# Edge one-hot stage: bf16 digits, with the word and first-digit weighing moved from the vector engine to Pool after the first steps

A Trainium2 kernel in raw Bass, reviewed for correctness before it was run.

## The reference

~~~python
import numpy as np
import jax
import jax.numpy as jnp
def _softmax(x, axis=-1):
    return jax.nn.softmax(x, axis=axis)
def _gelu(x):
    return jax.nn.gelu(x, approximate=True)
def _silu(x):
    return jax.nn.silu(x)
def _sigmoid(x):
    return jax.nn.sigmoid(x)
def _layernorm(x, axis=-1, eps=1e-05):
    m = jnp.mean(x, axis=axis, keepdims=True)
    v = jnp.var(x, axis=axis, keepdims=True)
    return (x - m) / jnp.sqrt(v + eps)
def _scatter_add(tgt, idx, src, axis=0):
    return tgt.at[idx].add(src)
def _segment_sum(src, seg, n):
    return jax.ops.segment_sum(src, seg, n)
kernel_name = 'mk_gnn_ffn_d1_gnn_r8_99539a'
def setup_inputs(seed: int=0):
    np.random.seed(seed)
    _w = jnp.asarray
    def _rec_inputs():
        import jax
        import jax.numpy as jnp
        _gk = jax.random.key(seed)
        x = -0.0002117 + 1 * jax.random.normal(jax.random.fold_in(_gk, 1), (12500, 256), jnp.float32)
        src = jax.random.randint(jax.random.fold_in(_gk, 2), (200000,), 0, 12500, jnp.int32)
        dst = jax.random.randint(jax.random.fold_in(_gk, 3), (200000,), 0, 12500, jnp.int32)
        _o = jnp.argsort(dst, stable=True)
        src = src[_o]
        dst = dst[_o]
        return (x, src, dst)
    x, src, dst = _rec_inputs()
    def _L0_gnn_setup():
        import jax, jax.numpy as jnp
        import numpy as np
        N_NODES = 12500
        N_EDGES = 400000
        IN_FEATS = 256
        OUT_FEATS = 256
        key = jax.random.key(seed)
        k1, k2, k3, k4 = jax.random.split(key, 4)
        x = jax.random.normal(k1, (N_NODES, IN_FEATS), dtype=jnp.float32)
        edge_index = jax.random.randint(k2, (2, N_EDGES), 0, N_NODES, dtype=jnp.int64)
        bound = 1.0 / np.sqrt(2 * IN_FEATS)
        W = jax.random.uniform(k3, (OUT_FEATS, 2 * IN_FEATS), minval=-bound, maxval=bound, dtype=jnp.float32)
        b = jax.random.uniform(k4, (OUT_FEATS,), minval=-bound, maxval=bound, dtype=jnp.float32)
        return {'x': x, 'edge_index': edge_index, 'W': W, 'b': b}
    _L0_gnn_all = _L0_gnn_setup()
    _L0_gnn_in = {k: v for k, v in _L0_gnn_all.items() if k in ('W', 'b')}
    del _L0_gnn_all
    def _L0_ffn_setup():
        import jax, jax.numpy as jnp
        import numpy as np
        NUM_EXPERTS = 8
        TOP_K = 2
        B, S, D = (8, 1024, 256)
        def _moe(tokens, router_w, w1, b1, w2, b2):
            N = tokens.shape[0]
            E = router_w.shape[0]
            logits = tokens.astype(jnp.float32) @ router_w.astype(jnp.float32).T
            probs = jax.nn.softmax(logits, axis=-1)
            rw, re = jax.lax.top_k(probs, TOP_K)
            if TOP_K > 1:
                rw = rw / jnp.maximum(rw.sum(-1, keepdims=True), 1e-12)
            rw = rw.astype(tokens.dtype)
            combine = jnp.zeros((N, E), tokens.dtype).at[jnp.arange(N)[:, None], re].set(rw)
            out = tokens
            for e in range(E):
                h = jax.nn.gelu(tokens @ w1[e] + b1[e], approximate=False)
                y = h @ w2[e] + b2[e]
                out = out + combine[:, e:e + 1] * y
            return out
        key = jax.random.key(seed)
        ks = jax.random.split(key, 4)
        scale = 1.0 / np.sqrt(D).astype(np.float32)
        return {'input_embeddings': jax.random.normal(ks[0], (B, S, D), jnp.float32), 'router_w': jax.random.normal(ks[1], (NUM_EXPERTS, D), jnp.float32) * scale, 'w1': jax.random.normal(ks[2], (NUM_EXPERTS, D, D), jnp.float32) * scale, 'b1': jnp.zeros((NUM_EXPERTS, D), jnp.float32), 'w2': jax.random.normal(ks[3], (NUM_EXPERTS, D, D), jnp.float32) * scale, 'b2': jnp.zeros((NUM_EXPERTS, D), jnp.float32)}
    _L0_ffn_all = _L0_ffn_setup()
    _L0_ffn_in = {k: v for k, v in _L0_ffn_all.items() if k in ('router_w', 'w1', 'b1', 'w2', 'b2')}
    del _L0_ffn_all
    return {'x': x, 'src': src, 'dst': dst, 'L0_gnn_W': _L0_gnn_in['W'], 'L0_gnn_b': _L0_gnn_in['b'], 'L0_ffn_router_w': _L0_ffn_in['router_w'], 'L0_ffn_w1': _L0_ffn_in['w1'], 'L0_ffn_b1': _L0_ffn_in['b1'], 'L0_ffn_w2': _L0_ffn_in['w2'], 'L0_ffn_b2': _L0_ffn_in['b2']}
def reference(x, src, dst, L0_gnn_W, L0_gnn_b, L0_ffn_router_w, L0_ffn_w1, L0_ffn_b1, L0_ffn_w2, L0_ffn_b2):
    import jax
    import jax.numpy as jnp
    def _L0_gnn_ref(x, edge_index, W, b):
        import jax, jax.numpy as jnp
        import numpy as np
        N_NODES = 12500
        N_EDGES = 400000
        IN_FEATS = 256
        OUT_FEATS = 256
        dst, src = (edge_index[0], edge_index[1])
        agg = jnp.zeros_like(x).at[dst].set(x[src])
        h = jnp.concatenate((x, agg), axis=-1)
        return h @ W.T + b
    def _L0_ffn_ref(input_embeddings, router_w, w1, b1, w2, b2):
        import jax, jax.numpy as jnp
        import numpy as np
        NUM_EXPERTS = 8
        TOP_K = 2
        B, S, D = (8, 1024, 256)
        def _moe(tokens, router_w, w1, b1, w2, b2):
            N = tokens.shape[0]
            E = router_w.shape[0]
            logits = tokens.astype(jnp.float32) @ router_w.astype(jnp.float32).T
            probs = jax.nn.softmax(logits, axis=-1)
            rw, re = jax.lax.top_k(probs, TOP_K)
            if TOP_K > 1:
                rw = rw / jnp.maximum(rw.sum(-1, keepdims=True), 1e-12)
            rw = rw.astype(tokens.dtype)
            combine = jnp.zeros((N, E), tokens.dtype).at[jnp.arange(N)[:, None], re].set(rw)
            out = tokens
            for e in range(E):
                h = jax.nn.gelu(tokens @ w1[e] + b1[e], approximate=False)
                y = h @ w2[e] + b2[e]
                out = out + combine[:, e:e + 1] * y
            return out
        b, s, d = input_embeddings.shape
        tokens = input_embeddings.reshape(b * s, d)
        return _moe(tokens, router_w, w1, b1, w2, b2).reshape(b, s, d)
    edge_index = jnp.stack([src, dst])
    x = x + _L0_gnn_ref(_layernorm(x, axis=-1), edge_index, L0_gnn_W, L0_gnn_b)
    x = x + _L0_ffn_ref(_layernorm(x, axis=-1)[None], L0_ffn_router_w, L0_ffn_w1, L0_ffn_b1, L0_ffn_w2, L0_ffn_b2)[0]
    return x
_drawn_inputs = setup_inputs
def setup_inputs(seed=0):
    import zlib
    import numpy as np
    out = dict(_drawn_inputs(seed))
    spreads = {'L0_ffn_b1': (0.0, 0.349), 'L0_ffn_b2': (0.0, 0.1)}
    factors = {}
    for name, (base, spread) in spreads.items():
        noise = np.random.default_rng([zlib.crc32(name.encode()), seed]).standard_normal(out[name].shape)
        drawn = base * np.exp(spread * noise) if base else spread * noise
        out[name] = jnp.asarray(drawn.astype(out[name].dtype))
    for name, factor in factors.items():
        out[name] = (out[name] * factor).astype(out[name].dtype)
    return out
~~~

## The kernel before

This version passed the check below.

Parts that the change does not touch are left out, as marked.

~~~python
import concourse.bass as bass
from concourse import mybir
from concourse.alu_op_type import AluOpType as ALU
from contextlib import ExitStack
P = 128
N = 12500
D = 256
E = 8
EDGES = 200000
T = (N + P - 1) // P
TAIL = N - (T - 1) * P
NP = T * P
CH = 125
NCH = EDGES // CH
GC = 32
NG = NCH // GC
BITS = 7
EXP0 = 16
POW0 = 4 * 6 + 1
KEPT = 70
LATE = 4
ND = NG // 2
LAG = 2
IB = ND - LAG
PA = ND + 1
WD = 8
ONE8 = 0x38
KP, KR = 100, 4
H1, H2 = 7, 14
TP = H1 * H2
assert TP >= T
KEY = 16384
B = 7
NB = T // B
G = E * (E - 1) // 2
NT = (N + G * (P - 1)) // P
AHEAD = 4
NW = (NT + AHEAD - 1) // AHEAD
EBITS = 3
ROW = D + 4
PADID = NP - 1
DEPTH = 8
BLK = 9
PAIRS = T // 2
LBANK = [2, 3, 6, 7]
TBANK = [0, 1, 4, 5]
PBANK = [4, 5, 0, 1, 6, 7]
RG = 28
ROUTED = [(n, min(RG, T - n)) for n in range(0, T, RG)]
PIECES = [(n, B) for n in range(0, T - B, B)] + [(91, 4), (95, 3)]
TURNED = [(n, t, min(2, first + more - t)) for n, (first, more) in enumerate(PIECES) for t in range(first, first + more, 2)]
OB = 7
SCALE = 64.0
EPS = 1e-5
# ... lines 55 to 58 left out
class Count:
    def __init__(self, eng, sem):
        self.eng, self.sem, self.base, self.n = eng, sem, 0, 0
    def start(self, base):
        self.base, self.n = base, 0
    def done(self, instruction):
        instruction.then_inc(self.sem, 1)
        self.n += 1
    def settle(self):
        self.eng.wait_ge(self.sem, self.base + self.n)
def gnn_moe(nc, x, src_cols, edge_rows, wg, bg, rw, w1, b1, w2, b2, out):
    f32, f16, bf16, i32, u16, u8, f8 = (mybir.dt.float32, mybir.dt.float16, mybir.dt.bfloat16, mybir.dt.int32, mybir.dt.uint16,
                               mybir.dt.uint8, mybir.dt.float8e4)
    ACT = mybir.ActivationFunctionType
    AX = mybir.AxisListType
    ds = bass.ds
    SIZE = {f32: 4, i32: 4, f16: 2, bf16: 2, u16: 2}
    agg_rows = nc.dram_tensor("agg_rows", [NP + P, D], f32).ap()
    tok_rows = nc.dram_tensor("tok_rows", [NP, ROW], f32).ap()
    key_rows = nc.dram_tensor("key_rows", [NCH, 2 * CH], i32).ap()
    ctx = ExitStack()
    with ctx:
        def sb(name, shape, dt):
            return ctx.enter_context(nc.sbuf_tensor(name, shape, dt))
        def sem(name):
            return ctx.enter_context(nc.semaphore(name))
# ... lines 85 to 130 left out
        class Arena:
            def __init__(self, base, size):
                self.at, self.base, self.size = 0, base, size
            def take(self, shape, dt):
                n = SIZE[dt]
                for s in shape[1:]:
                    n *= s
                a = self.base[0:shape[0], self.at:self.at + n].bitcast(dt)
                self.at += (n + 31) // 32 * 32
                assert self.at <= self.size, self.at
# ... lines 141 to 145 left out
        xs = Arena(big, T * D * 4).take([P, T, D], f32)
        one = Arena(arena, arena_bytes)
        block_of = one.take([CH, NCH], u16)
        word_of = one.take([CH, NCH], u16)
        byte_of = one.take([CH, NCH], u16)
        hi1 = one.take([CH, NCH], u16)
        hi2 = one.take([CH, NCH], u16)
        prep = Arena(arena, arena_bytes)
        prep.at = one.at
        src_rows = prep.take([P, NCH], i32)
        srcs = src_rows[0:CH, :].bitcast(u16).rearrange("p (n q) -> p n q", q=2)[:, :, 0]
        node = prep.take([CH, NCH], u16)
        part = prep.take([CH, NCH], u16)
        odd = prep.take([CH, NCH], u16)
        oh_lo = one.take([CH, 2 * GC, WD, WD], u16)
        oh_lo8 = oh_lo.rearrange("p c a w -> p (c a w)").bitcast(f8).rearrange("p (c n) -> p c n", n=P)
        oh_word = one.take([CH, 2 * GC, WD], bf16)
        oh_block = one.take([CH, 2 * GC, WD, 2], bf16)
        oh_hi = one.take([CH, GC, TP, 2], bf16)
        oh_1 = one.take([CH, GC, H1, 2], bf16)
        oh_2 = one.take([CH, GC, H2, 2], bf16)
        weigh = one.take([CH, GC, H1, 2], bf16)
        iota = one.take([P, P, 2], bf16)
        digit = one.take([CH, 2, 3, 2 * GC, 2], u16)
        iota8 = one.take([P, WD], bf16)
        xn = one.take([P, 2, 2, D], f32)
        rowh = one.take([P, 2, 2 * D], f16)
        rowl = one.take([P, 2, 2 * D], f16)
        xh = one.take([P, 2, 2 * D], f16)
        xl = one.take([P, 2, 2 * D], f16)
        pb = one.take([P, 2, 2 * D], f32)
        wst = one.take([P, 2, 2 * D], f32)
        wgf = wst.rearrange("p k d -> p (k d)")
        onesh = one.take([P, P], f16)
        brow = one.take([P, D], f16)
        bpart = xn[0:1, 0, :, :].rearrange("p a d -> p (a d)").bitcast(f16)[:, 0:3 * D].rearrange("p (n d) -> p n d", d=D)
        brest = pb[0:1, 0, 0:D]
        late = Arena(big, T * D * 4)
        late.at = KEPT * D * 4
        vbuf = late.take([P, NG, T], f32)
        two = Arena(arena, arena_bytes)
        t32 = Arena(arena, arena_bytes).take([P, 2, B, D], f32)
        er = two.take([P, 2, B, 2 * CH], i32)
        found = two.take([P, B, CH], f32)
        wm = two.take([P, B], f32)
# ... lines 191 to 210 left out
        part_i = three.take([G, 2, T], i32)
        base = three.take([64, T], bf16)
        gcol = three.take([G, 4], f32)
        gcol_i = three.take([G, 2], i32)
# ... lines 215 to 236 left out
        ob = four.take([P, DEPTH, D], f32)
        bank = [ctx.enter_context(nc.psum_tensor(f"bank{i}", [P, 512], f32)) for i in range(8)]
        s_src, s_small, s_wg = sem("s_src"), sem("s_small"), sem("s_wg")
        wgs_ready, s_edges, keys_ready, s_keys = sem("wgs_ready"), sem("s_edges"), sem("keys_ready"), sem("s_keys")
        s_x = [sem(f"s_x{i}") for i in range(KEPT // (2 * B))]
        s_late = [sem(f"s_late{i}") for i in range((T - KEPT) // LATE)]
        s_wst = [sem("s_wst0"), sem("s_wst1")]
        w_prep = sem("w_prep")
        zeroed, iota_ready, consts_ready = sem("zeroed"), sem("iota_ready"), sem("consts_ready")
        pool_done, vec_done, act_done = sem("pool_done"), sem("vec_done"), sem("act_done")
        self_taken = sem("self_taken")
        std_ready, ln_ready, var_ready = sem("std_ready"), sem("ln_ready"), sem("var_ready")
        onehots_ready, onehots_used = sem("onehots_ready"), sem("onehots_used")
        xn_ready, xt_ready, xh_ready, xl_ready = sem("xn_ready"), sem("xt_ready"), sem("xh_ready"), sem("xl_ready")
        rowh_ready, rowl_ready, w_high = sem("rowh_ready"), sem("rowl_ready"), sem("w_high")
        g_ready, self_added, agg_copied = sem("g_ready"), sem("self_added"), sem("agg_copied")
        brow_zeroed, bparts_ready, s_brows = sem("brow_zeroed"), sem("bparts_ready"), sem("s_brows")
        agg_stored = [sem("agg_stored0"), sem("agg_stored1")]
        s_brow = sem("s_brow")
        cid_ready, scaled = sem("cid_ready"), sem("scaled")
        tables_ready, linear_high = sem("tables_ready"), sem("linear_high")
        groups_begun, digits_ready, digits_used = sem("groups_begun"), sem("digits_ready"), sem("digits_used")
        er_full = [sem("er_full0"), sem("er_full1")]
        er_used, gat_ready = sem("er_used"), sem("gat_ready")
        consts3_ready = sem("consts3_ready")
        s_b2, b2_scaled = sem("s_b2"), sem("b2_scaled")
        pg_full = [sem("pg_full0"), sem("pg_full1")]
        pg_used = sem("pg_used")
        t_ready, tt_ready, ttc_ready, lg_ready = sem("t_ready"), sem("tt_ready"), sem("ttc_ready"), sem("lg_ready")
        ttl_ready, rw_ready = sem("ttl_ready"), sem("rw_ready")
        rows_stored = [sem("rows_stored0"), sem("rows_stored1")]
        m2_ready, lexp_ready = sem("m2_ready"), sem("lexp_ready")
        meta_ready, meta_stored = sem("meta_ready"), sem("meta_stored")
        hot_ready, counts_ready, nt_ready, start_ready = (sem("hot_ready"), sem("counts_ready"), sem("nt_ready"),
                                                          sem("start_ready"))
        ends_ready, spread_ready, place_ready, tabp_ready, tab_ready = (
            sem("ends_ready"), sem("spread_ready"), sem("place_ready"), sem("tabp_ready"), sem("tab_ready"))
        on_ready, on_used, gidx_ready = sem("on_ready"), sem("on_used"), sem("gidx_ready")
        onhi_ready, onval_ready = sem("onhi_ready"), sem("onval_ready")
        xg_full = [sem(f"xg_full{i}") for i in range(DEPTH)]
        xd_ready, xth_ready, xtl_ready, h_ready, gelu_ready, hh_ready, hl_ready, y_ready = (
            sem(n) for n in ("xd_ready", "xth_ready", "xtl_ready", "h_ready", "gelu_ready", "hh_ready", "hl_ready",
                             "y_ready"))
# ... lines 280 to 318 left out
        def load_experts(eng, known, i, u):
            k = u // AHEAD
            if u % AHEAD == 0 and u < NT:
                known[k] = word(eng, i * (DEPTH // AHEAD) + k)
        def experts_of(known, u):
# ... lines 324 to 326 left out
        def _(sp):
# ... lines 328 to 336 left out
            sp.wait_ge(s_src, 16)
            sp.dma_start(bgs[:, :], bg.rearrange("(a d) -> a d", a=1).broadcast_to([P, D])).then_inc(s_small, 16)
            load_x(0)
            sp.dma_start(wgf, wg).then_inc(s_wg, 16)
# ... lines 341 to 389 left out
            sp.dma_start(b2t.rearrange("p e d -> p (e d)"),
                         b2.rearrange("(a e) d -> a (e d)", a=1).broadcast_to([P, E * D])).then_inc(s_b2, 16)
            for n, (first, more) in enumerate(PIECES):
                sp.wait_ge(t_ready, first + more)
# ... lines 394 to 400 left out
        def _(pool):
            did = Count(pool, pool_done)
            gp = nc.gpsimd
            gp.iota(iota, [[1, P], [0, 2]], 0, 0, allow_small_or_imprecise_dtypes=True).then_inc(iota_ready, 1)
            gp.iota(iota8, [[1, WD]], 0, 0, allow_small_or_imprecise_dtypes=True).then_inc(iota_ready, 1)
            gp.memset(brow, 0.0).then_inc(brow_zeroed, 1)
            for j in range(GC):
                gp.memset(weigh.rearrange("p (g c) h q -> p g c h q", g=2)[:, :, j // 2, :, j % 2],
                          2.0 ** (BITS * j + EXP0 - 127)).then_inc(iota_ready, 1)
            gp.memset(onesh, 1.0).then_inc(consts_ready, 1)
            did.done(gp.iota(pow2[:, :].bitcast(f32), [[4, NG]], POW0, 0, allow_small_or_imprecise_dtypes=True))
            gp.memset(eps[:, :], EPS).then_inc(iota_ready, 1)
            did.done(gp.memset(minus1[:, :], -1.0))
            gp.iota(nid[:, :], [[P, T]], 0, 1, allow_small_or_imprecise_dtypes=True).then_inc(consts_ready, 1)
            did.done(gp.memset(ident[:, :], 0.0))
            did.done(gp.memset(identh[:, :], 0.0))
# ... lines 417 to 420 left out
            for m, v in ((ident, 1.0), (identh, 1.0), (nidenth, -1.0), (idents, SCALE)):
                gp.affine_select(out=m[:, :], in_=m[:, :], compare_op=ALU.not_equal, fill=v, base=0,
                                 pattern=[[-1, P]], channel_multiplier=1).then_inc(consts_ready, 1)
            gp.iota(kcode, [[KEY, CH]], KEY, 0).then_inc(consts3_ready, 1)
            def early_norm(p, k):
                of = ds(2 * p, 2)
                pool.wait_ge(std_ready, p + 1)
                first, rest = inv[:, 0, :], inv[:, 1, :]
                did.done(gp.tensor_tensor(first, stdb[:, k, :], minus1[:, :], ALU.pow))
# ... lines 430 to 441 left out
            gp.memset(qr[0:32, :], float(P)).then_inc(consts3_ready, 1)
            gp.iota(iota2[:, :, :], [[1, P], [0, 2]], 0, 0, allow_small_or_imprecise_dtypes=True).then_inc(consts3_ready, 1)
            gp.iota(tval[:, :], [[1, T]], 0, 0, allow_small_or_imprecise_dtypes=True).then_inc(consts3_ready, 1)
            did.done(gp.memset(identg[:, :, :], 0.0))
            gp.iota(jrow[:, :], [[1, NT]], 0, 0, allow_small_or_imprecise_dtypes=True).then_inc(consts3_ready, 1)
            gp.iota(pone[:, :], [[1, 1]], 1, 1, allow_small_or_imprecise_dtypes=True).then_inc(consts3_ready, 1)
            did.done(gp.memset(steps[:, 0:1], 0.0))
            did.done(gp.memset(steps[:, 1:2], 1.0))
            gp.iota(rank, [[-1, E]], E, 0, allow_small_or_imprecise_dtypes=True).then_inc(consts3_ready, 1)
            did.settle()
            gp.affine_select(out=tri, in_=tri, compare_op=ALU.is_gt, fill=0.0, base=0,
                             pattern=[[1, P]], channel_multiplier=-1).then_inc(consts3_ready, 1)
            def low_rows(p, k):
                pool.wait_ge(rowh_ready, p + 1)
                gp.tensor_tensor(rowl[:, k, :], xn[:, k, :, :].rearrange("p a d -> p (a d)"), rowh[:, k, :],
                                 ALU.subtract).then_inc(rowl_ready, 1)
            early_norm(0, 0)
            pool.wait_ge(linear_high, 2)
            pool.wait_ge(s_small, 48)
            did.done(gp.tensor_scalar(brest, bgs[0:1, 0:D], SCALE, None, ALU.mult))
            did.settle()
# ... lines 463 to 466 left out
            gp.tensor_tensor(bpart[:, 2, :], brest, bpart[:, 1, :], ALU.subtract).then_inc(bparts_ready, 1)
            early_norm(1, 1)
            pool.wait_ge(s_wg, 16)
            did.done(gp.tensor_scalar(wgf, wgf, SCALE, None, ALU.mult))
            did.settle()
            gp.tensor_tensor(wgs[:, 1, :, :].rearrange("p a b -> p (a b)"), wgf,
                             wgs[:, 0, :, :].rearrange("p a b -> p (a b)"), ALU.subtract).then_inc(wgs_ready, 1)
            low_rows(0, 0)
            early_norm(2, 0)
            low_rows(1, 1)
            pool.wait_ge(s_edges, 64)
            for q in range(4):
                dst = keys[q].rearrange("p (r c) -> p r c", r=KR)[:, :, CH:2 * CH]
                last = gp.tensor_tensor(dst, dst, kcode[0:KP, :].unsqueeze(1).broadcast_to([KP, KR, CH]), ALU.add)
            last.then_inc(keys_ready, 1)
            early_norm(3, 1)
            low_rows(2, 0)
            for first in (0, 32):
                did.done(gp.affine_select(out=identg[:, :, :], in_=identg[:, :, :], compare_op=ALU.not_equal, fill=1.0,
                                          base=-first, pattern=[[-1, G], [0, 2]], channel_multiplier=1))
                did.settle()
            g = -1
            for a in range(E - 1):
                g += E - 1 - a
                change = float(a + 3 - E) if a < E - 2 else 0.0
                for r, v in ((0, 1.0 if a < E - 2 else 0.0), (1, change)):
                    did.done(gp.affine_select(out=steps[:, r:r + 1], in_=steps[:, r:r + 1], compare_op=ALU.not_equal,
                                              fill=v, base=-g, pattern=[[0, 1]], channel_multiplier=1))
                did.settle()
            pool.sem_inc(consts3_ready, 1)
            for p in range(4, PA):
                early_norm(p, p % 2)
                if p <= ND - 1:
                    low_rows(p - 1, (p - 1) % 2)
            pool.wait_ge(s_keys, 64)
            pool.wait_ge(cid_ready, 1)
            for b in range(NB):
                if b >= 2:
                    pool.wait_ge(er_used, b - 1)
                for s in range(B):
                    t = b * B + s
                    gp.indirect_dma_start(er[:, b % 2, s, :], None, key_rows,
                                          bass.IndirectOffsetOnAxis(cid[:, t:t + 1], 0)).then_inc(er_full[b % 2], 16)
            pool.wait_ge(agg_stored[0], 16 * (T // 4 + 1))
            pool.wait_ge(agg_stored[1], 16 * (T // 4))
            pool.wait_ge(s_brow, 16)
            for n, (first, more) in enumerate(PIECES):
                pool.wait_ge(gat_ready, (first + more - 1) // B + 1)
                if n >= 2:
                    pool.wait_ge(pg_used, n - 1)
                for s in range(more):
                    t = first + s
                    gp.indirect_dma_start(pg[:, n % 2, s, :], None, agg_rows,
                                          bass.IndirectOffsetOnAxis(gat[:, t:t + 1], 0)).then_inc(pg_full[n % 2], 16)
            def gather_tile(j):
                gp.indirect_dma_start(xg[:, j % DEPTH, :], None, tok_rows,
                                      bass.IndirectOffsetOnAxis(gidx[:, j:j + 1], 0)).then_inc(xg_full[j % DEPTH], 16)
            for k in range(2):
                pool.wait_ge(rows_stored[k], 16 * len(PIECES[k::2]))
            pool.wait_ge(gidx_ready, 1)
            pool.wait_ge(meta_stored, 16)
            for j in range(DEPTH):
                gather_tile(j)
            for j in range(NT):
                pool.wait_ge(o_ready, j + 1)
                gp.indirect_dma_start(out, bass.IndirectOffsetOnAxis(gidx[:, j:j + 1], 0), ob[:, j % DEPTH, :], None,
                                      bounds_check=N - 1, oob_is_err=False).then_inc(out_stored[j % DEPTH], 16)
# ... lines 534 to 536 left out
        def _(act):
            sc = nc.scalar
            def take_groups(d):
                act.wait_ge(onehots_used, 2 * d + 2)
                sums = bank[4][:, 0:2 * TP].bitcast(u16).rearrange("p (g t h) -> p g t h", g=2, h=2)
                for h in range(2):
                    g = 2 * d + h
# ... lines 544 to 564 left out
            def deviation(p, k):
                act.wait_ge(var_ready, p - PA + 1)
                sc.activation(stdb[:, k, :], mvb[:, k, :, 1], ACT.Sqrt, bias=eps[:, :]).then_inc(std_ready, 1)
            def take_self(i, k):
# ... lines 569 to 599 left out
            def take_digits(d, k):
                if not isinstance(d, int) or d >= 2:
                    act.wait_ge(digits_used, d - 1)
                for n, table in enumerate((word_of, byte_of, block_of)):
                    last = sc.activation(digit[:, k, n, :, :], table[:, ds(2 * GC * d, 2 * GC)].unsqueeze(2)
                                         .broadcast_to([CH, 2 * GC, 2]), ACT.Copy)
                last.then_inc(digits_ready, 1)
            def act_pair(d, k, groups=True, ws=None, e=None):
                known = isinstance(d, int)
                i = d - LAG
                ahead = groups and (not known or d + 2 < PA)
                if ahead:
                    adid.start(before_pairs + 3 * d)
                    adid.done(sums(d + 2, k))
                if not groups and (not known or d + 1 < T // 2):
                    deviation(d + 1, 1 - k)
                if groups and (not known or d + 2 < ND):
                    take_digits(d + 2, k)
                if groups:
                    take_groups(d)
                if not known or 0 <= i + 1 < T // 2:
                    take_high(i + 1, 1 - k, known and i + 1 < 2)
                if ahead:
                    adid.settle()
                if not known or d < T // 2:
                    act.wait_ge(ln_ready, d + 1)
                if ahead:
                    means(k)
                    adid.settle()
                if known and d == 0:
                    act.wait_ge(s_brows, 48)
                if not known or d < T // 2:
                    normalise(d, k)
                if not known or d < ND - 1:
                    high_rows(d, k)
                if ahead:
# ... lines 636 to 638 left out
                if not known or i >= 0:
                    take_products(i, k, known and i < 2)
                if groups and (not known or i >= 0):
                    take_self(i, k)
# ... lines 643 to 693 left out
            for n, (first, more) in enumerate(PIECES):
                if n == 2:
                    act.wait_ge(s_b2, 16)
                    flat = b2t.rearrange("p e d -> p (e d)")
                    sc.activation(flat, flat, ACT.Copy, scale=SCALE).then_inc(b2_scaled, 1)
                act.wait_ge(var_ready, T // 2 - PA + n + 1)
                sc.activation(std[:, first:first + more], mv[:, first:first + more, 1], ACT.Sqrt,
                              bias=eps[:, :]).then_inc(std_ready, 1)
# ... lines 702 to 974 left out
        def _(dve):
            ve = nc.vector
            did = Count(dve, vec_done)
            def step(instruction):
                did.done(instruction)
                did.settle()
            dve.wait_ge(s_src, 16)
            step(ve.tensor_copy(node, srcs))
            ve.tensor_scalar(word_of, node, 1, WD - 1, ALU.logical_shift_right, ALU.bitwise_and)
            did.done(ve.tensor_scalar(odd, node, 1, None, ALU.bitwise_and))
            did.done(ve.tensor_scalar(part, node, BITS, None, ALU.logical_shift_right))
            ve.tensor_scalar(block_of, node, 4, WD - 1, ALU.logical_shift_right, ALU.bitwise_and)
            dve.wait_ge(vec_done, did.n - 1)
            ve.tensor_scalar(byte_of, odd, float(255 * ONE8), float(ONE8), ALU.mult, ALU.add).then_inc(tables_ready, 1)
            did.settle()
            step(ve.tensor_scalar(hi1, part, 1.0 / H2, -0.48, ALU.mult, ALU.add))
            did.done(ve.scalar_tensor_tensor(hi2, hi1, -float(H2), part, ALU.mult, ALU.add))
            def statistics(p, k):
                for h in range(2):
                    last = ve.bn_stats(bst3[:, 2 * k + h, :], xs[:, ds(2 * p + h, 1), :].rearrange("p a d -> p (a d)"))
                did.done(last)
            def variance(k):
                for h in range(2):
                    last = ve.bn_aggr(mvb[:, k, h, :], bst3[:, 2 * k + h, :])
                last.then_inc(var_ready, 1)
            def layer_norm(p, k):
                of = ds(2 * p, 2)
                dve.wait_ge(std_ready, p + 1)
                step(ve.reciprocal(rstd[:, of], stdb[:, k, :]))
                ve.scalar_tensor_tensor(nmr[:, of], mvb[:, k, :, 0], -1.0, rstd[:, of], ALU.mult, ALU.mult
                                        ).then_inc(ln_ready, 1)
            def pairs(table, d):
                return table[:, ds(2 * d * GC, 2 * GC)].rearrange("p (c q) -> p c q", q=2).unsqueeze(2)
            def digit_of(k, n):
                return digit[:, k, n, :, :].unsqueeze(2).broadcast_to([CH, 2 * GC, WD // 2, 2])
            words_split = oh_word.rearrange("p c (w q) -> p c w q", q=2)
            def eq_words(d, k):
                dve.wait_ge(digits_ready, d + 1)
                did.done(ve.tensor_tensor(words_split, iota8[0:CH, :].rearrange("p (w q) -> p w q", q=2).unsqueeze(1)
                                          .broadcast_to([CH, 2 * GC, WD // 2, 2]), digit_of(k, 0), ALU.is_equal))
            def eq_blocks(k):
                ve.tensor_tensor(oh_block, iota[0:CH, 0:WD, :].unsqueeze(1).broadcast_to([CH, 2 * GC, WD, 2]),
                                 digit[:, k, 2, :, :].unsqueeze(2).broadcast_to([CH, 2 * GC, WD, 2]), ALU.is_equal)
            def word_bytes(k):
                ve.tensor_tensor(words_split, words_split, digit_of(k, 1), ALU.mult).then_inc(digits_used, 1)
            def low_onehots(h):
                of = slice(h * GC, (h + 1) * GC)
                shape = [CH, GC, WD, WD // 2, 2]
                return ve.tensor_tensor(oh_lo[:, of, :, :].rearrange("p c a (w q) -> p c a w q", q=2),
                                        words_split[:, of, :, :].unsqueeze(2).broadcast_to(shape),
                                        oh_block[:, of, :, :].unsqueeze(3).broadcast_to(shape), ALU.mult)
            def first_high(d):
                did.done(ve.tensor_tensor(oh_1, iota[0:CH, 0:H1, :].unsqueeze(1).broadcast_to([CH, GC, H1, 2]),
                                          pairs(hi1, d).broadcast_to([CH, GC, H1, 2]), ALU.is_equal))
            def second_high(d):
                ve.tensor_tensor(oh_2, iota[0:CH, 0:H2, :].unsqueeze(1).broadcast_to([CH, GC, H2, 2]),
                                 pairs(hi2, d).broadcast_to([CH, GC, H2, 2]), ALU.is_equal)
            def weigh_high():
                did.done(ve.tensor_tensor(oh_1, oh_1, weigh, ALU.mult))
            def high_products():
                shape = [CH, GC, H1, H2, 2]
                ve.tensor_tensor(oh_hi.rearrange("p c (a b) q -> p c a b q", a=H1), oh_2.unsqueeze(2).broadcast_to(shape),
                                 oh_1.unsqueeze(3).broadcast_to(shape), ALU.mult).then_inc(onehots_ready, 1)
            def add_self(i, k):
                dve.wait_ge(g_ready, i + 1)
                xp = xs[:, ds(2 * i, 2), :].rearrange("p a d -> p (a d)")
                ve.scalar_tensor_tensor(xp, bank[2 + k][:, :], 1.0 / SCALE, xp, ALU.mult, ALU.add
                                        ).then_inc(self_added, 1)
            def low_pair(i, k):
                dve.wait_ge(xh_ready, i + 1)
                dve.wait_ge(g_ready, i - 1)
                ve.tensor_tensor(xl[:, k, :], bank[k][:, :], xh[:, k, :], ALU.subtract).then_inc(xl_ready, 1)
            def low_weight(m, k, ws, e):
                dve.wait_ge(w_high, m + 1)
                for c in range(2):
                    high, low = (ws[n][c][:, ds(e, 1), :].rearrange("p e f -> p (e f)") for n in range(2))
                    last = ve.scalar_tensor_tensor(low, wst[:, k, c * D:(c + 1) * D], SCALE, high, ALU.mult, ALU.subtract)
                last.then_inc(w_prep, 1)
            latest = latest_found[:, :]
            def edge_step(d, k, base):
                known = isinstance(d, int)
                more = not known or d < ND - 1
                did.start(base)
                high_products()
                if more:
                    did.settle()
                    eq_words(d + 1, 1 - k)
                    eq_blocks(1 - k)
                    dve.wait_ge(onehots_ready, d + 1)
                    first_high(d + 1)
                    dve.wait_ge(vec_done, base + 1)
                    word_bytes(1 - k)
                    second_high(d + 1)
                    did.settle()
                    weigh_high()
                    dve.wait_ge(digits_used, d + 2)
                    dve.wait_ge(onehots_used, 2 * d + 1)
                    low_onehots(0)
                    dve.wait_ge(onehots_used, 2 * d + 2)
                    dve.wait_ge(vec_done, base + 3)
                    did.done(low_onehots(1))
                else:
                    dve.wait_ge(scaled, ND - 1)
                    left = NG - 2
                    while left % 2 == 0:
                        left //= 2
                        step(ve.tensor_tensor(vbuf[:, 0:left, :], vbuf[:, 0:left, :], vbuf[:, left:2 * left, :], ALU.max))
                    step(ve.tensor_tensor(latest, vbuf[:, 0, :], vbuf[:, 1, :], ALU.max))
                    for g in range(2, left):
                        step(ve.tensor_tensor(latest, latest, vbuf[:, g, :], ALU.max))
            dve.wait_ge(iota_ready, 3 + GC)
            first_high(0)
            did.settle()
            second_high(0)
            weigh_high()
            eq_words(0, 0)
            eq_blocks(0)
            did.settle()
            word_bytes(0)
            dve.wait_ge(digits_used, 1)
            low_onehots(0)
            did.done(low_onehots(1))
            per = 4
            for d in range(4):
                edge_step(d, d % 2, did.base + did.n)
            before = did.base + did.n - 4 * per
            with dve.Fori(2, ND // 2) as j:
                for k in range(2):
                    edge_step(2 * j + k, k, before + per * (2 * j + k))
            edge_step(ND - 1, (ND - 1) % 2, before + per * (ND - 1))
            for c in range(len(s_x)):
                dve.wait_ge(s_x[c], 16)
            def node_step(d):
                for c in range(len(s_late)):
                    if 2 * (d + 1) == KEPT + c * LATE:
                        dve.wait_ge(s_late[c], 16 if c < len(s_late) - 1 else 32)
                if d + 1 < T // 2:
                    statistics(d + 1, (d + 1) % 2)
                    did.settle()
                    variance((d + 1) % 2)
                if ND - 1 <= d - LAG < T // 2:
                    low_pair(d - LAG, d % 2)
                if d - LAG - 1 >= IB:
                    add_self(d - LAG - 1, (d - LAG - 1) % 2)
                m = d - ND - 1
                if 0 <= m < 2 * E:
                    low_weight(m, m % 2, (w1s, w2s)[m // E], m % E)
                if PA <= d < T // 2:
                    layer_norm(d, d % 2)
            dve.wait_ge(consts_ready, 7)
            dve.wait_ge(consts3_ready, 10)
            dve.wait_ge(scaled, ND)
            did.settle()
            for g in (NG - 2, NG - 1):
# ... lines 1129 to 1138 left out
            ve.memset(xs[:, T - 1, :], 0.0).then_inc(zeroed, 1)
            steps_left = list(range(ND, T // 2 + LAG + 1))
            for d in steps_left[:2]:
                node_step(d)
            for b in range(NB):
                of = slice(b * B, (b + 1) * B)
                dve.wait_ge(er_full[b % 2], 16 * B * (b // 2 + 1))
                for s in range(B):
                    t = b * B + s
                    last = ve.scalar_tensor_tensor(found[:, s, :], er[:, b % 2, s, 0:CH], nid[:, t:t + 1],
                                                   er[:, b % 2, s, CH:2 * CH], ALU.is_equal, ALU.mult)
                    if s == B // 2:
                        for d in steps_left[2 * b + 2:2 * b + 3]:
# ... lines 1152 to 1155 left out
                ve.tensor_copy(wmi, wm)
                step(ve.tensor_scalar(wabs, wm, 0.0, float(NP), ALU.is_equal, ALU.mult))
                step(ve.tensor_scalar(wmi, wmi, KEY - 1, None, ALU.bitwise_and))
                ve.tensor_tensor(gat[:, of], wmi, wabs, ALU.add).then_inc(gat_ready, 1)
                for d in steps_left[2 * b + 3:2 * b + 4]:
                    node_step(d)
            def route(c):
# ... lines 1163 to 1165 left out
                def wide(a):
                    return a[:, of].unsqueeze(2).broadcast_to([P, n, E])
                rk = rank.unsqueeze(1).broadcast_to([P, n, E])
                logit = bank[LBANK[c]][:, 0:n * E].rearrange("p (t e) -> p t e", e=E)
                lg, oh = lgc[:, 0:n, :], ohc[:, 0:n, :]
                a, b, u, v, w = (x[:, 0:n] for x in (av, bv, uu, vv, ww))
                step(ve.tensor_reduce(mx[:, of], logit, AX.X, ALU.max))
                step(ve.tensor_tensor(lg, logit, wide(mx), ALU.subtract))
                step(ve.scalar_tensor_tensor(oh, lg, 0.0, rk, ALU.is_equal, ALU.mult))
                step(ve.tensor_reduce(q1[:, of], oh, AX.X, ALU.max))
                step(ve.tensor_tensor(oh, rk, wide(q1), ALU.is_equal))
                step(ve.scalar_tensor_tensor(lg, oh, -1e30, lg, ALU.mult, ALU.add))
                step(ve.tensor_reduce(m2[:, of], lg, AX.X, ALU.max))
                step(ve.tensor_tensor(oh, lg, wide(m2), ALU.is_equal))
                step(ve.tensor_tensor(oh, oh, rk, ALU.mult))
                step(ve.tensor_reduce(q2[:, of], oh, AX.X, ALU.max))
# ... lines 1182 to 1189 left out
                step(ve.scalar_tensor_tensor(pidp[:, of], u, 0.5, w, ALU.mult, ALU.add))
                ve.tensor_tensor(hot[:, pairs_of, :, :], iota2[:, 1:G + 1, :].unsqueeze(1).broadcast_to([P, n // 2, G, 2]),
                                 pidp[:, of].rearrange("p (t q) -> p t q", q=2).unsqueeze(2).broadcast_to([P, n // 2, G, 2]),
                                 ALU.is_equal).then_inc(hot_ready, 1)
            def low_turned(upto):
                while low_turned.done < upto:
# ... lines 1196 to 1235 left out
            ve.memset(zeros, 0.0)
            ve.memset(base, 0.0)
            ve.memset(codes, 0.0)
            for n in range(AHEAD):
# ... lines 1240 to 1362 left out
def kernel(x, src, dst, L0_gnn_W, L0_gnn_b, L0_ffn_router_w, L0_ffn_w1, L0_ffn_b1, L0_ffn_w2, L0_ffn_b2):
# ... lines 1364 to 1383 left out
    args = [nc.dram_tensor(k, v.shape, mb.dt.from_np(v.dtype), kind="ExternalInput").ap() for k, v in arrays.items()]
    out = nc.dram_tensor("out", (N, D), mb.dt.float32, kind="ExternalOutput").ap()
# ... lines 1386 to 1388 left out
~~~

## The change

The edge loop is bound by the vector engine, so two of its multiplies per step are handed to Pool: weighing the word one-hots by their byte code, and weighing `oh_1` by `weigh`. The first steps keep both on the vector engine while Pool is busy with setup; from step 4 on Pool does them between its layer-norm duties. Four semaphores, `words_equal`, `words_weighed`, `first_equal` and `first_weighed`, carry the hand-over, and `digits_used` moves to the first low one-hot product. The digit tables become bf16 so that both operands of each product share one dtype.

~~~diff
--- before.py
+++ after.py
@@ -165,9 +165,9 @@
         oh_1 = one.take([CH, GC, H1, 2], bf16)
         oh_2 = one.take([CH, GC, H2, 2], bf16)
         weigh = one.take([CH, GC, H1, 2], bf16)
         iota = one.take([P, P, 2], bf16)
-        digit = one.take([CH, 2, 3, 2 * GC, 2], u16)
+        digit = one.take([CH, 2, 3, 2 * GC, 2], bf16)
         iota8 = one.take([P, WD], bf16)
         xn = one.take([P, 2, 2, D], f32)
         rowh = one.take([P, 2, 2 * D], f16)
         rowl = one.take([P, 2, 2 * D], f16)
@@ -254,8 +254,10 @@
         agg_stored = [sem("agg_stored0"), sem("agg_stored1")]
         s_brow = sem("s_brow")
         cid_ready, scaled = sem("cid_ready"), sem("scaled")
         tables_ready, linear_high = sem("tables_ready"), sem("linear_high")
+        words_equal, words_weighed = sem("words_equal"), sem("words_weighed")
+        first_equal, first_weighed = sem("first_equal"), sem("first_weighed")
         groups_begun, digits_ready, digits_used = sem("groups_begun"), sem("digits_ready"), sem("digits_used")
         er_full = [sem("er_full0"), sem("er_full1")]
         er_used, gat_ready = sem("er_used"), sem("gat_ready")
         consts3_ready = sem("consts3_ready")
@@ -493,12 +495,21 @@
                     did.done(gp.affine_select(out=steps[:, r:r + 1], in_=steps[:, r:r + 1], compare_op=ALU.not_equal,
                                               fill=v, base=-g, pattern=[[0, 1]], channel_multiplier=1))
                 did.settle()
             pool.sem_inc(consts3_ready, 1)
-            for p in range(4, PA):
-                early_norm(p, p % 2)
-                if p <= ND - 1:
-                    low_rows(p - 1, (p - 1) % 2)
+            early_norm(4, 0)
+            low_rows(3, 1)
+            for d in range(4, ND):
+                if d + 1 < ND:
+                    pool.wait_ge(words_equal, d + 2)
+                    gp.tensor_tensor(oh_word.rearrange("p c (w q) -> p c w q", q=2), oh_word.rearrange("p c (w q) -> p c w q", q=2),
+                                     digit[:, (d + 1) % 2, 1, :, :].unsqueeze(2).broadcast_to([CH, 2 * GC, WD // 2, 2]),
+                                     ALU.mult).then_inc(words_weighed, 1)
+                    pool.wait_ge(first_equal, d + 2)
+                    gp.tensor_tensor(oh_1, oh_1, weigh, ALU.mult).then_inc(first_weighed, 1)
+                early_norm(d + 1, (d + 1) % 2)
+                if d <= ND - 2:
+                    low_rows(d, d % 2)
             pool.wait_ge(s_keys, 64)
             pool.wait_ge(cid_ready, 1)
             for b in range(NB):
                 if b >= 2:
@@ -1009,29 +1020,30 @@
                 return digit[:, k, n, :, :].unsqueeze(2).broadcast_to([CH, 2 * GC, WD // 2, 2])
             words_split = oh_word.rearrange("p c (w q) -> p c w q", q=2)
             def eq_words(d, k):
                 dve.wait_ge(digits_ready, d + 1)
-                did.done(ve.tensor_tensor(words_split, iota8[0:CH, :].rearrange("p (w q) -> p w q", q=2).unsqueeze(1)
-                                          .broadcast_to([CH, 2 * GC, WD // 2, 2]), digit_of(k, 0), ALU.is_equal))
+                ve.tensor_tensor(words_split, iota8[0:CH, :].rearrange("p (w q) -> p w q", q=2).unsqueeze(1)
+                                 .broadcast_to([CH, 2 * GC, WD // 2, 2]), digit_of(k, 0), ALU.is_equal
+                                 ).then_inc(words_equal, 1)
             def eq_blocks(k):
                 ve.tensor_tensor(oh_block, iota[0:CH, 0:WD, :].unsqueeze(1).broadcast_to([CH, 2 * GC, WD, 2]),
                                  digit[:, k, 2, :, :].unsqueeze(2).broadcast_to([CH, 2 * GC, WD, 2]), ALU.is_equal)
             def word_bytes(k):
-                ve.tensor_tensor(words_split, words_split, digit_of(k, 1), ALU.mult).then_inc(digits_used, 1)
+                ve.tensor_tensor(words_split, words_split, digit_of(k, 1), ALU.mult).then_inc(words_weighed, 1)
             def low_onehots(h):
                 of = slice(h * GC, (h + 1) * GC)
                 shape = [CH, GC, WD, WD // 2, 2]
                 return ve.tensor_tensor(oh_lo[:, of, :, :].rearrange("p c a (w q) -> p c a w q", q=2),
                                         words_split[:, of, :, :].unsqueeze(2).broadcast_to(shape),
                                         oh_block[:, of, :, :].unsqueeze(3).broadcast_to(shape), ALU.mult)
             def first_high(d):
-                did.done(ve.tensor_tensor(oh_1, iota[0:CH, 0:H1, :].unsqueeze(1).broadcast_to([CH, GC, H1, 2]),
-                                          pairs(hi1, d).broadcast_to([CH, GC, H1, 2]), ALU.is_equal))
+                ve.tensor_tensor(oh_1, iota[0:CH, 0:H1, :].unsqueeze(1).broadcast_to([CH, GC, H1, 2]),
+                                 pairs(hi1, d).broadcast_to([CH, GC, H1, 2]), ALU.is_equal).then_inc(first_equal, 1)
             def second_high(d):
                 ve.tensor_tensor(oh_2, iota[0:CH, 0:H2, :].unsqueeze(1).broadcast_to([CH, GC, H2, 2]),
                                  pairs(hi2, d).broadcast_to([CH, GC, H2, 2]), ALU.is_equal)
             def weigh_high():
-                did.done(ve.tensor_tensor(oh_1, oh_1, weigh, ALU.mult))
+                ve.tensor_tensor(oh_1, oh_1, weigh, ALU.mult).then_inc(first_weighed, 1)
             def high_products():
                 shape = [CH, GC, H1, H2, 2]
                 ve.tensor_tensor(oh_hi.rearrange("p c (a b) q -> p c a b q", a=H1), oh_2.unsqueeze(2).broadcast_to(shape),
                                  oh_1.unsqueeze(3).broadcast_to(shape), ALU.mult).then_inc(onehots_ready, 1)
@@ -1061,19 +1073,21 @@
                     eq_words(d + 1, 1 - k)
                     eq_blocks(1 - k)
                     dve.wait_ge(onehots_ready, d + 1)
                     first_high(d + 1)
-                    dve.wait_ge(vec_done, base + 1)
-                    word_bytes(1 - k)
+                    if known and d < 4:
+                        dve.wait_ge(words_equal, d + 2)
+                        word_bytes(1 - k)
                     second_high(d + 1)
-                    did.settle()
-                    weigh_high()
-                    dve.wait_ge(digits_used, d + 2)
+                    if known and d < 4:
+                        dve.wait_ge(first_equal, d + 2)
+                        weigh_high()
+                    dve.wait_ge(words_weighed, d + 2)
                     dve.wait_ge(onehots_used, 2 * d + 1)
-                    low_onehots(0)
+                    low_onehots(0).then_inc(digits_used, 1)
                     dve.wait_ge(onehots_used, 2 * d + 2)
-                    dve.wait_ge(vec_done, base + 3)
                     did.done(low_onehots(1))
+                    dve.wait_ge(first_weighed, d + 2)
                 else:
                     dve.wait_ge(scaled, ND - 1)
                     left = NG - 2
                     while left % 2 == 0:
@@ -1082,20 +1096,22 @@
                     step(ve.tensor_tensor(latest, vbuf[:, 0, :], vbuf[:, 1, :], ALU.max))
                     for g in range(2, left):
                         step(ve.tensor_tensor(latest, latest, vbuf[:, g, :], ALU.max))
             dve.wait_ge(iota_ready, 3 + GC)
+            did.settle()
             first_high(0)
-            did.settle()
             second_high(0)
+            dve.wait_ge(first_equal, 1)
             weigh_high()
             eq_words(0, 0)
             eq_blocks(0)
-            did.settle()
+            dve.wait_ge(words_equal, 1)
             word_bytes(0)
-            dve.wait_ge(digits_used, 1)
-            low_onehots(0)
+            dve.wait_ge(words_weighed, 1)
+            dve.wait_ge(first_weighed, 1)
+            low_onehots(0).then_inc(digits_used, 1)
             did.done(low_onehots(1))
-            per = 4
+            per = 1
             for d in range(4):
                 edge_step(d, d % 2, did.base + did.n)
             before = did.base + did.n - 4 * per
             with dve.Fori(2, ND // 2) as j:
~~~

## The check

The check is the build for the chip, then a run in the instruction-level simulator with its race detector on. The run must end, and the outputs must be finite and agree with the reference within bounds. The ways it can end:

A. it passes
B. a data race: two accesses to the same memory (SBUF, PSUM or DRAM) that nothing orders, a PSUM bank conflict among them
C. a semaphore race: a wait that different increments can meet, or an increment or clear that is not ordered with a wait and can change what the wait sees
D. deadlock or hang: instructions wait on each other for ever, whether the build finds the cycle, the simulator stops, or the run times out
E. NaN or inf turns up in an output or on the way
F. wrong values: finite, but they differ from the reference by more than the check allows
G. a read of memory that was never written or still holds another tile's data, or an access out of bounds
H. the build refuses the kernel: no space, an operand or instruction that the hardware rules do not allow, or a check of the builder such as low-precision accumulation
I. the chip stops the program with an error

## The review, before the run

**Numerics.** `digit` holds 0..7 and byte codes 56 or 255·56+56 = 14336 = 1.75·2^13. All are exact in bf16, and the products with 0/1 are exact too. The tile size is unchanged, since u16 and bf16 are both 2 bytes.

**Counts.**
- `words_equal` and `first_equal` reach d+2 in step d. Pool's unrolled waits run over d = 4..23, as `Fori(2, 12)` does.
- The vector engine raises `words_weighed` and `first_weighed` to 5 (one in the prologue, d = 0..3). Pool raises them from 6.
- Pool's first increment follows `words_equal >= 6`, which the vector engine reaches only after its own waits for 5, so the mixed writers are ordered.
- `per = 1` matches the single `did.done(low_onehots(1))`. Step 24 starts at `before + 24`.
- `early_norm` still covers 4..25 and `low_rows` 3..23, in the old order.

**`digit`.** ACT rewrites slot d%2 after `digits_used >= d-1`. That count now comes from `low_onehots(0)` of step d-3, which waited for Pool's product. This is safe.

**`oh_word`, `oh_1`.** Pool's in-place products wait for `words_equal` and `first_equal`. `low_onehots(0)` waits for `words_weighed`, and the next `high_products` follows `first_weighed, d + 2`. Both are safe.

**Deadlock.** Pool's product for step e needs digits from `act_pair(e-2)`, PE groups e-2, `early_norm(e-1)` and `low_rows(e-2)`. All look back, and no cycle shows in the visible code.

**`oh_block`, the least trusted place.** `eq_blocks(1 - k)` writes it with no increment, and `low_onehots(0)` reads it.
- In the old code `word_bytes`, on the vector engine after `eq_blocks`, raised `digits_used`. The wait `digits_used, d + 2` therefore proved `eq_blocks` finished.
- For d < 4 `word_bytes` still does this through `words_weighed`.
- For d >= 4 `words_weighed` comes from Pool, which waited only for `words_equal`. That increment sits on `eq_words`, the instruction before `eq_blocks`.
- The remaining waits are `onehots_ready, d + 1` (`high_products(d)`, earlier) and `onehots_used, 2 * d + 1` (PE work on step d). Neither depends on `eq_blocks(d+1)`.
- At d = 4 the reader passes on `words_weighed >= 6` and `onehots_used >= 9`, and neither implies that `oh_block` has landed.

**`oh_2`, the same gap.** `second_high(d + 1)` has no increment.
- Formerly `weigh_high` followed it, and `vec_done, base + 3` covered both before the next `high_products`.
- Now the closing `first_weighed, d + 2` comes from Pool after `first_equal`, raised by `first_high`, which precedes `second_high`.
- `low_onehots(0)` raises `digits_used`, which the vector engine no longer waits for. `did.settle()` in the next step comes after `high_products`.
- So from d = 4 `high_products(d+1)` reads `oh_2` with no completion wait.

**Does program order suffice?** The Trainium skill, "VectorE: DVE Perf Modes", says the drain between vector instructions does not make a same-engine read after a write safe without a semaphore. It also records that one intervening vector instruction removed the stale read in the measured cases, and here two instructions stand between each pair.

The kernel's own habit is strict, however. `dve.wait_ge(vec_done, did.n - 1)` guards `odd` across two intervening instructions, and the old `vec_done, base + 1` guarded `oh_word` across `eq_blocks` and `first_high`. Even the write after a read on `oh_1` has `onehots_ready, d + 1`. Distance was never relied on in the visible code that passed, so a detector that asks for a semaphore will object. The simulated values may still be right, because the instructions execute in order.

Chances: A 0.09, B 0.83, C 0.02, D 0.03, E 0.00, F 0.01, G 0.01, H 0.01, I 0.00.

Forecast: B

## The result

The version failed with a data race.

~~~text
RaceCondition: Single-core race (core 0)
READ(arena) without proper synchronization with prior op WRITE(arena) which is DVE instruction #55, but this READ is only synchronized with DVE instructions through #54.
Prior Instruction I-22116 : DVE TensorTensor out=[dt.bfloat16@arena_set+12608:[[35328, 125], [1, 1024]]] in=[dt.bfloat16@arena_set+21696:[[35328, 125], [0, 64], [1, 16]], dt.bfloat16@arena_set+22592:[[35328, 125], [2, 64], [0, 8], [1, 2]]] op=AluOpType.is_equal 
Current Instruction I-22144 : DVE TensorTensor wait:S[onehots_used]>=R[DVE_tmp_22141] out=[dt.uint16@arena_set+8000:[[35328, 125], [1, 2048]]] in=[dt.bfloat16@arena_set+12096:[[35328, 125], [8, 32], [0, 8], [1, 8]], dt.bfloat16@arena_set+12608:[[35328, 125], [2, 256], [0, 4], [1, 2]]] op=AluOpType.mult  update:S[digits_used]++1
~~~

## The repair

A later version passed the same check. Against the failing version:

~~~diff
--- before.py
+++ after.py
@@ -1075,23 +1075,25 @@
                     dve.wait_ge(onehots_ready, d + 1)
                     first_high(d + 1)
                     if known and d < 4:
                         dve.wait_ge(words_equal, d + 2)
                         word_bytes(1 - k)
                     second_high(d + 1)
                     if known and d < 4:
                         dve.wait_ge(first_equal, d + 2)
                         weigh_high()
+                    dve.wait_ge(first_equal, d + 2)
                     dve.wait_ge(words_weighed, d + 2)
                     dve.wait_ge(onehots_used, 2 * d + 1)
                     low_onehots(0).then_inc(digits_used, 1)
                     dve.wait_ge(onehots_used, 2 * d + 2)
                     did.done(low_onehots(1))
+                    dve.wait_ge(digits_used, d + 2)
                     dve.wait_ge(first_weighed, d + 2)
                 else:
                     dve.wait_ge(scaled, ND - 1)
                     left = NG - 2
                     while left % 2 == 0:
                         left //= 2
                         step(ve.tensor_tensor(vbuf[:, 0:left, :], vbuf[:, 0:left, :], vbuf[:, left:2 * left, :], ALU.max))
                     step(ve.tensor_tensor(latest, vbuf[:, 0, :], vbuf[:, 1, :], ALU.max))
                     for g in range(2, left):
@@ -1104,18 +1106,19 @@
             weigh_high()
             eq_words(0, 0)
             eq_blocks(0)
             dve.wait_ge(words_equal, 1)
             word_bytes(0)
             dve.wait_ge(words_weighed, 1)
             dve.wait_ge(first_weighed, 1)
             low_onehots(0).then_inc(digits_used, 1)
             did.done(low_onehots(1))
+            dve.wait_ge(digits_used, 1)
             per = 1
             for d in range(4):
                 edge_step(d, d % 2, did.base + did.n)
             before = did.base + did.n - 4 * per
             with dve.Fori(2, ND // 2) as j:
                 for k in range(2):
                     edge_step(2 * j + k, k, before + per * (2 * j + k))
             edge_step(ND - 1, (ND - 1) % 2, before + per * (ND - 1))
             for c in range(len(s_x)):
~~~

## Which parts matter

Each of these was run through the same check:

- only the part of the repair at lines 1084 to 1084 (from `dve.wait_ge(words_weighed, d + 2)`) of the failing version: failed with a data race, as before
- only the part of the repair at lines 1089 to 1089 (from `dve.wait_ge(first_weighed, d + 2)`) of the failing version: failed with a data race, as before
- only the part of the repair at lines 1113 to 1113 (from `per = 1`) of the failing version: failed with a data race, as before
- the repair without its part at lines 1084 to 1084 (from `dve.wait_ge(words_weighed, d + 2)`) of the failing version: failed with a data race, as before
- the repair without its part at lines 1089 to 1089 (from `dve.wait_ge(first_weighed, d + 2)`) of the failing version: failed with a data race, as before
- the repair without its part at lines 1113 to 1113 (from `per = 1`) of the failing version: passed the check

## Why

**Fault.** `eq_blocks(1 - k)` writes `oh_block` and raises no semaphore. `low_onehots(0)` reads `oh_block` later in the same step, on the same engine. From step 4 on, no wait between them shows that the write is complete.

**Where it strikes.** Every vector-engine line from the top of that block to the loop is printed, so the compute instructions can be counted.
- Eight table instructions come first, then eight in the prologue (`first_high(0)` to `low_onehots(1)`), making 16.
- Steps 0 to 3 issue nine each, which brings the count to 52.
- In step 4, `high_products` is 53, `eq_words` is 54 and `eq_blocks` is 55.

These are the numbers in the message: the prior write is DVE instruction #55, and the read is synchronized "only" through #54. The shapes agree. The prior instruction writes 1024 bf16 elements, which is `oh_block` (64·8·2). The current instruction updates `digits_used`, which is `low_onehots(0)`.

**Why #54.** Before the read, step 4 waits for `words_weighed` >= 6 and `onehots_used` >= 9.
- The sixth `words_weighed` comes from Pool, which had waited for `words_equal` >= 6. That increment sits on `eq_words`, #54, so the chain through Pool covers #54 and stops.
- `onehots_used` >= 9 is PE work on one-hots built before `eq_blocks`.

**Why it was covered before.** The old `word_bytes` ran on the vector engine after `eq_blocks` and raised `digits_used`. The old wait `dve.wait_ge(digits_used, d + 2)` therefore also covered `eq_blocks`. So did the old `did.settle()` before `weigh_high()`, which waited for `first_high`, also later than `eq_blocks`. In steps 0 to 3 of the new version `word_bytes` still runs there and raises `words_weighed`, so those steps pass. From step 4 on, moving the two products to Pool removed both covers: `word_bytes` with its increment, and the wait that stood before `weigh_high`.

**The second gap.** `second_high(d + 1)` writes `oh_2` with no increment, and the next step's `high_products` reads it. The old `weigh_high` followed it on the vector engine, and `vec_done, base + 3` covered both. Now `first_weighed` comes from Pool after `first_equal`, which `first_high` raises before `second_high`. `did.settle()` comes only after `high_products`.

**Repair.** `dve.wait_ge(first_equal, d + 2)` before `low_onehots(0)` waits for `first_high`, which follows `eq_blocks`, so `oh_block` is covered. `dve.wait_ge(digits_used, d + 2)` at the end of the step waits for `low_onehots(0)`, which follows `second_high`, so `oh_2` is covered. Both wait on completions of later instructions of the same engine. The vector engine's queue is in order, so they order each pair and do not merely hide it from the checker.

The runs decide which parts count. Each of these two waits alone still raced, and the repair without either one raced. The repair without the prologue wait `dve.wait_ge(digits_used, 1)` passed, so that line is not needed. There, `first_weighed` >= 1 is raised by the vector engine's own `weigh_high`, after `second_high(0)`.

In steps 0 to 3 the two needed waits look redundant by the same reasoning; not run. The prior instruction in the message reads the bf16 `digit` table as an input (offset 22592), but the raced bytes are those of `oh_block`; the repair leaves the table and the order of Pool's loop alone.

**Not settled.** The part runs say only that a data race came back, without its message. That the second one is on `oh_2` follows from the code, not from printed text.

## On a chip

Harm is not shown. The Trainium skill ("VectorE: DVE Perf Modes") says the drain does not make a same-engine read after a write safe, but one intervening vector instruction removed the stale read in its measured cases. By the code two vector instructions stand between each of these pairs, so a chip may well give right values, though no stated rule guarantees it.

## The review in hindsight

The review was right on the letter, the buffer and the step. The deciding move was asking what each replaced wait had also covered: "That increment sits on `eq_words`, the instruction before `eq_blocks`." The message repeats this as synchronized through #54 when #55 was needed.

It also found the second gap on `oh_2`. The part runs support it: the `first_equal` wait alone still raced, and leaving out the closing `digits_used` wait raced as well.

It then weighed whether two intervening instructions would satisfy the checker. It settled that from the old kernel's own waits across the same distance, such as `vec_done, base + 1`. No real flaw shows.

## What to carry to other kernels

When an instruction moves to another engine, list every earlier unsignalled instruction whose completion its increment used to prove, as well as its own result. Of the first engine's work, a chain through the other engine proves only what that other engine had waited for, up to the instruction carrying that increment. For each same-engine write and later read, name an explicit drain between them, or a wait on the writer or on a later datapath instruction of that in-order engine; an increment on a DMA or on a nop does not by itself prove the write complete, unless the engine had already waited for it or drained, and two instructions in between did not satisfy this checker. After finding one such pair, look for others, since here two separate waits were needed.
